# Router logits produced token-major straight into PSUM, and filler matmuls placed in the PE stream at phase boundaries

A Trainium2 kernel in raw Bass, reviewed for correctness before it was run.

## The reference

~~~python
import numpy as np
import jax
import jax.numpy as jnp
def _softmax(x, axis=-1):
    return jax.nn.softmax(x, axis=axis)
def _gelu(x):
    return jax.nn.gelu(x, approximate=True)
def _silu(x):
    return jax.nn.silu(x)
def _sigmoid(x):
    return jax.nn.sigmoid(x)
def _layernorm(x, axis=-1, eps=1e-05):
    m = jnp.mean(x, axis=axis, keepdims=True)
    v = jnp.var(x, axis=axis, keepdims=True)
    return (x - m) / jnp.sqrt(v + eps)
def _scatter_add(tgt, idx, src, axis=0):
    return tgt.at[idx].add(src)
def _segment_sum(src, seg, n):
    return jax.ops.segment_sum(src, seg, n)
kernel_name = 'mk_macaron_d1_jaxref_r8_b718cc'
def setup_inputs(seed: int=0):
    np.random.seed(seed)
    _w = jnp.asarray
    def _L0_attn_setup():
        import jax, jax.numpy as jnp
        import numpy as np
        import math
        D_MODEL = 128
        N_HEADS = 16
        D_HEAD = D_MODEL // N_HEADS
        MAX_SEQ_LEN = 256
        BASE = 10000.0
        def _rope_tables(L):
            pos = jnp.arange(L, dtype=jnp.float32)[:, None]
            freqs = jnp.exp(-math.log(BASE) * jnp.arange(0, D_HEAD, 2, dtype=jnp.float32) / D_HEAD)
            angles = pos * freqs
            return (jnp.sin(angles), jnp.cos(angles))
        def _apply_rope(x, sin, cos):
            s = sin[None, :, None, :]
            c = cos[None, :, None, :]
            x_even, x_odd = (x[..., ::2], x[..., 1::2])
            rot_even = x_even * c - x_odd * s
            rot_odd = x_even * s + x_odd * c
            return jnp.stack([rot_even, rot_odd], axis=-1).reshape(x.shape)
        key = jax.random.key(seed)
        k0, k1, k2, k3, k4 = jax.random.split(key, 5)
        B, L = (2, 256)
        scale = 1.0 / math.sqrt(D_MODEL)
        return {'x': jax.random.normal(k0, (B, L, D_MODEL), dtype=jnp.float32), 'W_q': jax.random.normal(k1, (D_MODEL, D_MODEL), dtype=jnp.float32) * scale, 'W_k': jax.random.normal(k2, (D_MODEL, D_MODEL), dtype=jnp.float32) * scale, 'W_v': jax.random.normal(k3, (D_MODEL, D_MODEL), dtype=jnp.float32) * scale, 'W_o': jax.random.normal(k4, (D_MODEL, D_MODEL), dtype=jnp.float32) * scale}
    _L0_attn_in = _L0_attn_setup()
    def _L0_ffn_setup():
        import jax, jax.numpy as jnp
        import numpy as np
        B, S, H, F, E = (1, 256, 128, 256, 8)
        def _swiglu(x, wg, wu, wd):
            return jax.nn.silu(x @ wg.T) * (x @ wu.T) @ wd.T
        key = jax.random.key(seed)
        ks = jax.random.split(key, 8)
        sc = 1.0 / np.sqrt(H)
        scf = 1.0 / np.sqrt(F)
        return {'hidden_states': jax.random.normal(ks[0], (B, S, H), jnp.float32), 'gate_w': jax.random.normal(ks[1], (E, H), jnp.float32) * sc, 'shared_gate': jax.random.normal(ks[2], (F, H), jnp.float32) * sc, 'shared_up': jax.random.normal(ks[3], (F, H), jnp.float32) * sc, 'shared_down': jax.random.normal(ks[4], (H, F), jnp.float32) * scf, 'r_gate': jax.random.normal(ks[5], (E, F, H), jnp.float32) * sc, 'r_up': jax.random.normal(ks[6], (E, F, H), jnp.float32) * sc, 'r_down': jax.random.normal(ks[7], (E, H, F), jnp.float32) * scf}
    _L0_ffn_in = _L0_ffn_setup()
    _d = {'L0_attn_x': _L0_attn_in['x'], 'L0_attn_W_q': _L0_attn_in['W_q'], 'L0_attn_W_k': _L0_attn_in['W_k'], 'L0_attn_W_v': _L0_attn_in['W_v'], 'L0_attn_W_o': _L0_attn_in['W_o'], 'L0_ffn_gate_w': _L0_ffn_in['gate_w'], 'L0_ffn_shared_gate': _L0_ffn_in['shared_gate'], 'L0_ffn_shared_up': _L0_ffn_in['shared_up'], 'L0_ffn_shared_down': _L0_ffn_in['shared_down'], 'L0_ffn_r_gate': _L0_ffn_in['r_gate'], 'L0_ffn_r_up': _L0_ffn_in['r_up'], 'L0_ffn_r_down': _L0_ffn_in['r_down']}
    _x0 = _d['L0_attn_x']
    _d['L0_attn_x'] = jax.random.normal(jax.random.fold_in(jax.random.key(seed), 1), (8, 256, 128), dtype=_x0.dtype)
    del _x0
    return _d
def reference(L0_attn_x, L0_attn_W_q, L0_attn_W_k, L0_attn_W_v, L0_attn_W_o, L0_ffn_gate_w, L0_ffn_shared_gate, L0_ffn_shared_up, L0_ffn_shared_down, L0_ffn_r_gate, L0_ffn_r_up, L0_ffn_r_down):
    def _L0_attn_ref(x, W_q, W_k, W_v, W_o):
        import jax, jax.numpy as jnp
        import numpy as np
        import math
        D_MODEL = 128
        N_HEADS = 16
        D_HEAD = D_MODEL // N_HEADS
        MAX_SEQ_LEN = 256
        BASE = 10000.0
        def _rope_tables(L):
            pos = jnp.arange(L, dtype=jnp.float32)[:, None]
            freqs = jnp.exp(-math.log(BASE) * jnp.arange(0, D_HEAD, 2, dtype=jnp.float32) / D_HEAD)
            angles = pos * freqs
            return (jnp.sin(angles), jnp.cos(angles))
        def _apply_rope(x, sin, cos):
            s = sin[None, :, None, :]
            c = cos[None, :, None, :]
            x_even, x_odd = (x[..., ::2], x[..., 1::2])
            rot_even = x_even * c - x_odd * s
            rot_odd = x_even * s + x_odd * c
            return jnp.stack([rot_even, rot_odd], axis=-1).reshape(x.shape)
        B, L, _ = x.shape
        sin, cos = _rope_tables(L)
        q = (x @ W_q.T).reshape(B, L, N_HEADS, D_HEAD)
        k = (x @ W_k.T).reshape(B, L, N_HEADS, D_HEAD)
        v = (x @ W_v.T).reshape(B, L, N_HEADS, D_HEAD)
        q = _apply_rope(q, sin, cos)
        k = _apply_rope(k, sin, cos)
        scores = jnp.einsum('blhd,bshd->bhls', q, k) / math.sqrt(D_HEAD)
        weights = jax.nn.softmax(scores, axis=-1)
        out = jnp.einsum('bhls,bshd->blhd', weights, v).reshape(B, L, D_MODEL)
        return out @ W_o.T
    def _L0_ffn_ref(hidden_states, gate_w, shared_gate, shared_up, shared_down, r_gate, r_up, r_down):
        import jax, jax.numpy as jnp
        import numpy as np
        B, S, H, F, E = (1, 256, 128, 256, 8)
        def _swiglu(x, wg, wu, wd):
            return jax.nn.silu(x @ wg.T) * (x @ wu.T) @ wd.T
        b, s, h = hidden_states.shape
        x = hidden_states.reshape(-1, h)
        shared_out = _swiglu(x, shared_gate, shared_up, shared_down)
        logits = x @ gate_w.T
        top_id = jnp.argmax(logits, axis=-1)
        score = jax.nn.sigmoid(jnp.max(logits, axis=-1))
        xs = x * score[:, None]
        def body(acc, ws):
            wg, wu, wd, e = ws
            xe = jnp.where((top_id == e)[:, None], xs, 0.0)
            return (acc + _swiglu(xe, wg, wu, wd), None)
        acc0 = jnp.zeros_like(x)
        routed_out, _ = jax.lax.scan(body, acc0, (r_gate, r_up, r_down, jnp.arange(E)))
        return (shared_out + routed_out).reshape(b, s, h)
    x = L0_attn_x
    x = x + 0.5 * _L0_ffn_ref(_layernorm(x, axis=-1), L0_ffn_gate_w, L0_ffn_shared_gate, L0_ffn_shared_up, L0_ffn_shared_down, L0_ffn_r_gate, L0_ffn_r_up, L0_ffn_r_down)
    x = x + _L0_attn_ref(_layernorm(x, axis=-1), L0_attn_W_q, L0_attn_W_k, L0_attn_W_v, L0_attn_W_o)
    x = x + 0.5 * _L0_ffn_ref(_layernorm(x, axis=-1), L0_ffn_gate_w, L0_ffn_shared_gate, L0_ffn_shared_up, L0_ffn_shared_down, L0_ffn_r_gate, L0_ffn_r_up, L0_ffn_r_down)
    return x
_drawn_inputs = setup_inputs
def setup_inputs(seed=0):
    import zlib
    import numpy as np
    out = dict(_drawn_inputs(seed))
    spreads = {}
    factors = {}
    for name, (base, spread) in spreads.items():
        noise = np.random.default_rng([zlib.crc32(name.encode()), seed]).standard_normal(out[name].shape)
        drawn = base * np.exp(spread * noise) if base else spread * noise
        out[name] = jnp.asarray(drawn.astype(out[name].dtype))
    for name, factor in factors.items():
        out[name] = (out[name] * factor).astype(out[name].dtype)
    return out
~~~

## The kernel before

This version passed the check below.

Parts that the change does not touch are left out, as marked.

~~~python
from contextlib import ExitStack
import concourse.bass as bass
from concourse import mybir
from concourse.alu_op_type import AluOpType as ALU
import numpy as np
ACT = mybir.ActivationFunctionType
AX = mybir.AxisListType
F32 = mybir.dt.float32
BF16 = mybir.dt.bfloat16
I32 = mybir.dt.int32
U32 = mybir.dt.uint32
P = 128
D = 128
B, L = 8, 256
H, DH = 16, 8
F = 256
E = 8
N = B * L
TILES = N // P
CHUNK = 4
CHUNKS = TILES // CHUNK
SLOT_TILES = TILES + E - 1
LOAD = 4
LOADS = -(-SLOT_TILES // LOAD)
ROW = D + 1
EPS = 1e-5
KROWS = 64
MCOL = 6 * DH
QUADS = H // 4
def build(nc, x_in, wqkv_in, wo_in, wgate_in, shgu_in, shdn_in, rgu_in, rdn_in, tab_in, tabb_in, out):
    ctx = ExitStack()
    with ctx:
        def sb(name, shape, dt):
            return ctx.enter_context(nc.sbuf_tensor(name, shape, dt))
        def sem(name):
            return ctx.enter_context(nc.semaphore(name))
        def sems(name, n):
            return [sem(f"{name}{i}") for i in range(n)]
        x = sb("x", [P, TILES, D], F32)
        wqkv = sb("wqkv", [D, 3 * D], F32)
        wo = sb("wo", [D, D], F32)
        wgate = sb("wgate", [D, 32], F32)
        shgu = sb("shgu", [D, 2 * F], F32)
        shdn = sb("shdn", [P, 2, D], F32)
        rgu = sb("rgu", [D, E * 2 * F], F32)
        rdn = sb("rdn", [P, E * 2 * D], F32)
        tab = sb("tab", [P, TAB_COLS], F32)
        tabb = sb("tabb", [P, TABB_COLS], BF16)
        ident = tab[:, 0:P]
        cos = tab[:, P:P + 2 * DH].rearrange("p (t n) -> p t n", t=2)
        sin = tab[:, P + 2 * DH:P + 4 * DH].rearrange("p (t n) -> p t n", t=2)
        o = P + 4 * DH
        steps128 = tab[:, o:o + 16]
        before = tab[:, o + 16:o + 80].rearrange("p (e f) -> p e f", e=E)
        eminus8 = tab[:, o + 80:o + 88]
        tile_no = tab[:, o + 88:o + 88 + SLOT_TILES]
        token_no = tab[:, o + 88 + SLOT_TILES:o + 88 + SLOT_TILES + TILES]
        spare_no = tab[:, o + 88 + SLOT_TILES + TILES:TAB_COLS]
        identb = tabb[:, 0:P]
        upper = tabb[:, P:2 * P]
        onesb = tabb[:, 2 * P:3 * P]
        stats = sb("stats", [P, TILES, 6], F32)
        meanvar = sb("meanvar", [P, TILES, 2], F32)
        rstd = sb("rstd", [P, TILES], F32)
        neghalf = sb("neghalf", [P, TILES], F32)
        xn = sb("xn", [P, TILES, D], F32)
        xnT = sb("xnT", [D, N], F32)
        lgT = sb("lgT", [P, 512], F32)
        lg = sb("lg", [P, TILES, E], F32)
        top = sb("top", [P, TILES], F32)
        is_top = sb("is_top", [P, TILES, E], F32)
        first_top = sb("first_top", [P, TILES], F32)
        onehot = sb("onehot", [P, TILES, E], F32)
        onehotb = sb("onehotb", [P, TILES, E], BF16)
        tanh_half = sb("tanh_half", [P, TILES], F32)
        score = sb("score", [P, TILES], F32)
        table_use = sb("table_use", [P, 3], F32)
        over = sb("over", [P, E, 16], F32)
        etiles = sb("etiles", [P, E], F32)
        etb = sb("etb", [P, E, E], F32)
        estart128 = sb("estart128", [P, E], F32)
        eend = sb("eend", [P, E], F32)
        slot8 = sb("slot8", [P, TILES, E], F32)
        slotf = sb("slotf", [P, TILES], F32)
# ... lines 85 to 99 left out
        xs_dram = nc.dram_tensor("xs_sorted", (SLOT_TILES * P, ROW), F32, kind="Internal").ap()
        xs_slots = xs_dram.rearrange("(j p) d -> p j d", p=P)
        y_dram = nc.dram_tensor("y_by_token", (N + SLOT_TILES * P, D), F32, kind="Internal").ap()
# ... lines 103 to 116 left out
        negmax = sb("negmax", [P, 2, 2, H], F32)
        mrem = sb("mrem", [P, 2, H // 2], F32)
        probs = sb("probs", [P, 8, 2 * L], F32)
        pvs = sb("pvs", [P, 2, L], F32)
        rden = sb("rden", [P, 16, 2], F32)
        oatt = sb("oatt", [P, 2, D], F32)
        oT = sb("oT", [D, L], F32)
        bank = [ctx.enter_context(nc.psum_tensor(f"bank{i}", [P, 512], F32)) for i in range(8)]
        work, sbank, stbank, pvbank = bank[0:2], bank[2:4], bank[4:7], bank[7]
        x_loaded = sems("x_loaded", CHUNKS)
        gate_loaded = sem("gate_loaded")
        tab_loaded, shw_loaded, rw_loaded, aw_loaded = (sem(n) for n in ("tab_loaded", "shw_loaded", "rw_loaded", "aw_loaded"))
        consts_set, slots_set, slots_cleared = sem("consts_set"), sem("slots_set"), sem("slots_cleared")
        ln_stats, ln_rstd, xn_ready = sem("ln_stats"), sem("ln_rstd"), sem("xn_ready")
        xT_filled, xT_copied = sem("xT_filled"), sem("xT_copied")
        lgT_filled, lgT_copied, lg_filled, lg_copied = (sem(n) for n in ("lgT_filled", "lgT_copied", "lg_filled", "lg_copied"))
        top_ready, tanh_ready, score_ready, onehot_ready = (sem(n) for n in ("top_ready", "tanh_ready", "score_ready", "onehot_ready"))
        rank_filled, slot_ready, xs_ready, scattered = (sem(n) for n in ("rank_filled", "slot_ready", "xs_ready", "scattered"))
        expert_ready = sem("expert_ready")
        sg_filled, su_filled, ssilu, sh_ready, sy_filled, sy_added = (sem(n) for n in ("sg_filled", "su_filled", "ssilu", "sh_ready", "sy_filled", "sy_added"))
        xg_loaded = sems("xg_loaded", LOADS)
        gT_filled, gT_copied, gu_filled, rsilu, rh_ready = (sem(n) for n in ("gT_filled", "gT_copied", "gu_filled", "rsilu", "rh_ready"))
        hT_filled, hT_copied, ry_filled, ys_ready = (sem(n) for n in ("hT_filled", "hT_copied", "ry_filled", "ys_ready"))
        y_scattered, y_loaded = sem("y_scattered"), sems("y_loaded", CHUNKS)
        ffn_added, out_stored = sem("ffn_added"), sem("out_stored")
        dve_step, pool_step = sem("dve_step"), sem("pool_step")
        uses = ["qa", "ka", "qkv0", "qkv1", "back", "mb", "qb", "kb", "oT", "wo", "xT", "ma"]
        lag = dict(qa=1, ka=1, qkv0=2, qkv1=2, back=-1, mb=0, qb=1, kb=1, oT=-1, wo=-1, xT=3, ma=1)
        filled = {n: sem("filled_" + n) for n in uses}
        emptied = {n: sem("emptied_" + n) for n in uses}
        a_stats, a_rstd, a_xn = sem("a_stats"), sem("a_rstd"), sem("a_xn")
        roped, rotated, part1, rem_ready, part2, part3, vx_ready = (sem(n) for n in ("roped", "rotated", "part1", "rem_ready", "part2", "part3", "vx_ready"))
        s_filled, s_reduced, m_split = sem("s_filled"), sem("s_reduced"), sem("m_split")
        st_filled, exp_done, pv_done, pv_copied = sem("st_filled"), sem("exp_done"), sem("pv_done"), sem("pv_copied")
        o_ready = sem("o_ready")
        class Steps:
            def __init__(self, eng, s):
                self.eng, self.s, self.n = eng, s, 0
            def link(self, ins):
                ins.then_inc(self.s, 1)
                self.n += 1
                self.eng.wait_ge(self.s, self.n)
        HH = H // 2
        AHEAD = 4
        class Turn:
# ... lines 162 to 165 left out
            def unit(self, n):
                k = n + H - HH + AHEAD
                b, half, k = (self.i + k // H, k % H // HH, k % HH)
                return (b, half, k) if 0 <= b < B else None
            def early(self, late):
                c = self.i - late - (B - CHUNKS + 1)
                return c if 0 <= c < CHUNKS - 1 else None
        EARLY_TURNED = (2, 4, 10)
        def st_bank(i, h):
            return (H * i + h) % 3
        def attention(turn):
            for i in range(-3, B + 1):
# ... lines 178 to 183 left out
        def _(sp):
            xv = x_in.rearrange("(c i p) d -> c p i d", p=P, i=CHUNK)
            sp.dma_start(x[:, 0:CHUNK, :], xv[0]).then_inc(x_loaded[0], 16)
            sp.dma_start(tab[:], tab_in).then_inc(tab_loaded, 16)
            sp.dma_start(tabb[:], tabb_in).then_inc(tab_loaded, 16)
            sp.dma_start(wgate[:], wgate_in).then_inc(gate_loaded, 16)
            for c in range(1, CHUNKS):
                sp.dma_start(x[:, c * CHUNK:(c + 1) * CHUNK, :], xv[c]).then_inc(x_loaded[c], 16)
            sp.dma_start(shgu[:], shgu_in).then_inc(shw_loaded, 16)
            sp.dma_start(shdn[:], shdn_in).then_inc(shw_loaded, 16)
# ... lines 194 to 199 left out
            for n in range(2):
# ... lines 201 to 210 left out
                for c in range(CHUNKS):
                    sp.dma_start(yg[:, c * CHUNK:(c + 1) * CHUNK, :], yv[c]).then_inc(y_loaded[c], 16)
            ov = out.rearrange("(c i p) d -> c p i d", p=P, i=CHUNK)
            for c in range(CHUNKS):
                sp.wait_ge(ffn_added, TILES + (c + 1) * CHUNK)
                sp.dma_start(ov[c], x[:, c * CHUNK:(c + 1) * CHUNK, :]).then_inc(out_stored, 16)
            sp.wait_ge(out_stored, 16 * CHUNKS)
        @block.gpsimd
# ... lines 219 to 338 left out
        def _(act):
            a = nc.scalar
            def copy_chunk(n, c):
                act.wait_ge(xT_filled, n * CHUNKS + c + 1)
                a.copy(xnT[:, c * 512:(c + 1) * 512], bank[2 + c % 2][:]).then_inc(xT_copied, 1)
            def ffn(n):
                for c in range(CHUNKS - 1 if n else 0, CHUNKS):
                    copy_chunk(n, c)
                def silu(c):
# ... lines 348 to 350 left out
                    for k in range(2):
                        ins = a.activation(sgate[:, k, :], bank[2 + k][:], ACT.Silu)
                        ins.then_inc(ssilu, 1)
                act.wait_ge(top_ready, n + 1)
                a.activation(tanh_half[:], top[:], ACT.Tanh, scale=0.5).then_inc(tanh_ready, 1)
                act.wait_ge(score_ready, n + 1)
                for i in range(TILES):
# ... lines 358 to 363 left out
                def copy_gT(j):
                    act.wait_ge(gT_filled, r + j + 1)
                    a.copy(xgT[:, j % 2, :], bank[j % 2][:, 0:P]).then_inc(gT_copied, 1)
                def turn(j, u, has):
                    if has(1):
                        act.wait_ge(gu_filled, r + j + 2)
                        if r + j + 1 >= 2:
                            act.wait_ge(rh_ready, r + j)
                        a.activation(rsg[:, 1 - u, :], bank[3 - u][:, 0:F], ACT.Silu).then_inc(rsilu, 1)
                    if has(3):
                        copy_gT(j + 3)
                    if has(0):
                        act.wait_ge(hT_filled, r + j + 1)
                        if r + j >= 2:
                            act.wait_ge(ry_filled, r + j - 1)
                        a.copy(rhT[:, u, :, :].rearrange("p k s -> p (k s)"), bank[4 + u][:, 0:2 * P]).then_inc(hT_copied, 1)
                copy_gT(0)
                copy_gT(1)
                routed(turn)
            def turn(T):
# ... lines 384 to 396 left out
                def copy_queries(name):
# ... lines 398 to 400 left out
                    a.copy(qT[w][:, h0:h0 + 4, :].rearrange("p r s -> p (r s)"),
                        work[uses.index(name) % 2][:].bitcast(BF16)).then_inc(emptied[name], 1)
                def part(t, rows, src, into, ready, done):
                    act.wait_ge(ready, 2 * (i + 2) + t + 1)
                    if ready is rotated and i >= 0:
# ... lines 406 to 447 left out
        def _(dve):
            v_ = nc.vector
            st = Steps(dve, dve_step)
            def normalise(o_, x_, mv, r_):
                return v_.tensor_scalar(o_, x_, mv, r_, ALU.subtract, ALU.mult)
            def moments(n, c):
                if n == 0:
                    dve.wait_ge(x_loaded[c], 16)
                else:
                    dve.wait_ge(emptied["wo"], 2 * c + 2)
                for i in range(c * CHUNK, (c + 1) * CHUNK):
                    ins = v_.bn_stats(stats[:, i, :], x[:, i, :])
                st.link(ins)
                for i in range(c * CHUNK, (c + 1) * CHUNK):
                    ins = v_.bn_aggr(meanvar[:, i, :], stats[:, i, :])
                ins.then_inc(ln_stats, 1)
            def normalise_chunk(n, c):
                dve.wait_ge(ln_rstd, n * CHUNKS + c + 1)
                for i in range(c * CHUNK, (c + 1) * CHUNK):
                    ins = normalise(xn[:, i, :], x[:, i, :], meanvar[:, i, 0:1], rstd[:, i:i + 1])
                    ins.then_inc(xn_ready, 1)
            def ffn(n):
                for c in range(CHUNKS - 1 if n else 0, CHUNKS):
                    if n or c:
                        moments(n, c)
                    if c and not n:
                        normalise_chunk(n, c - 1)
                normalise_chunk(n, CHUNKS - 1)
                dve.wait_ge(lgT_filled, n + 1)
                v_.tensor_copy(lgT[:], bank[7][:]).then_inc(lgT_copied, 1)
                dve.wait_ge(lg_filled, n + 1)
                src = bank[0][:].rearrange("p (c g k) -> p g c k", c=4, g=4)[:, :, :, 0:E]
                st.link(v_.tensor_copy(lg[:].rearrange("p (g c) e -> p g c e", g=4), src))
                lg_all = lambda a_: a_[:].unsqueeze(2).to_broadcast([P, TILES, E])
                v_.tensor_reduce(top[:], lg[:], AX.X, ALU.max).then_inc(top_ready, 1)
                dve.wait_ge(top_ready, n + 1)
                st.link(v_.tensor_tensor(is_top[:], lg[:], lg_all(top), ALU.is_equal))
                em8 = eminus8.unsqueeze(1).to_broadcast([P, TILES, E])
                st.link(v_.tensor_tensor(is_top[:], is_top[:], em8, ALU.mult))
                st.link(v_.tensor_reduce(first_top[:], is_top[:], AX.X, ALU.min))
                st.link(v_.tensor_tensor(onehot[:], em8, lg_all(first_top), ALU.is_equal))
                v_.tensor_copy(onehotb[:], onehot[:]).then_inc(onehot_ready, 1)
                dve.wait_ge(tanh_ready, n + 1)
                v_.tensor_scalar(score[:], tanh_half[:], 0.5, 0.5, ALU.mult, ALU.add).then_inc(score_ready, 1)
                def shared_hidden(c):
                    k0 = n * CHUNKS + c
                    dve.wait_ge(ssilu, 2 * k0 + 2)
                    if k0 >= 2:
                        dve.wait_ge(sy_filled, k0 - 1)
                    for k in range(2):
                        dve.wait_ge(su_filled, 2 * k0 + k + 1)
                        ins = v_.tensor_tensor(sh[:, c % 2, k, :], sgate[:, k, :], bank[4 + k][:], ALU.mult)
                    ins.then_inc(sh_ready, 1)
                def shared_add(c):
                    dve.wait_ge(sy_filled, n * CHUNKS + c + 1)
                    s = slice(c * CHUNK, (c + 1) * CHUNK)
                    xc = x[:, s, :].rearrange("p i d -> p (i d)")
                    v_.scalar_tensor_tensor(out=xc, in0=bank[6][:], scalar=0.5, in1=xc, op0=ALU.mult, op1=ALU.add).then_inc(sy_added, 1)
                dve.wait_ge(rank_filled, n + 1)
                rank = bank[7][:, 0:(TILES + 1) * E].rearrange("p (i e) -> p i e", e=E)
                st.link(v_.tensor_tensor(over[:], rank[:, TILES, :].unsqueeze(2).to_broadcast([P, E, 16]),
                                         steps128.unsqueeze(1).to_broadcast([P, E, 16]), ALU.is_gt))
                st.link(v_.tensor_reduce(etiles[:], over[:], AX.X, ALU.add))
                st.link(v_.tensor_tensor(etb[:], before, etiles[:].unsqueeze(1).to_broadcast([P, E, E]), ALU.mult))
                st.link(v_.tensor_reduce(estart128[:], etb[:], AX.X, ALU.add))
                st.link(v_.tensor_tensor(slot8[:], rank[:, 0:TILES, :], estart128[:].unsqueeze(1).to_broadcast([P, TILES, E]), ALU.add))
                st.link(v_.tensor_tensor(slot8[:], slot8[:], onehot[:], ALU.mult))
                st.link(v_.tensor_reduce(slotf[:], slot8[:], AX.X, ALU.add))
                v_.tensor_copy(slot[:], slotf[:]).then_inc(slot_ready, 1)
                st.link(v_.scalar_tensor_tensor(out=eend[:], in0=estart128[:], scalar=1.0 / P, in1=etiles[:], op0=ALU.mult, op1=ALU.add))
                st.link(v_.tensor_tensor(ended[:], eend[0:1, :].unsqueeze(1).to_broadcast([1, SLOT_TILES, E]),
                                         tile_no[0:1, :].unsqueeze(2).to_broadcast([1, SLOT_TILES, E]), ALU.is_le))
                st.link(v_.tensor_reduce(expertf[:], ended[:], AX.X, ALU.add))
                st.link(v_.tensor_scalar(expertf[:], expertf[:], float(E - 1), None, ALU.min))
                v_.tensor_copy(expert[:], expertf[:]).then_inc(expert_ready, 1)
                shared_hidden(0)
# ... lines 524 to 528 left out
                def turn(j, u, has):
                    if has(1):
                        dve.wait_ge(rsilu, r + j + 2)
                        if r + j >= 1:
                            dve.wait_ge(hT_filled, r + j)
                        v_.tensor_tensor(rh[:, 1 - u, :], rsg[:, 1 - u, :], bank[3 - u][:, F:2 * F], ALU.mult).then_inc(rh_ready, 1)
                    if has(-1):
                        dve.wait_ge(ry_filled, r + j)
                        v_.tensor_copy(ys[:, j - 1, :], bank[6 + (1 - u)][:, 0:D]).then_inc(ys_ready, 1)
                routed(turn)
                if n:
                    add_experts(n, 0, TILES)
            def add_experts(n, i0, i1):
                if i0 == 0:
                    dve.wait_ge(sy_added, CHUNKS * (n + 1))
                while i0 < i1:
                    i = min(i1, (i0 // CHUNK + 1) * CHUNK)
                    dve.wait_ge(y_loaded[i0 // CHUNK], 16 * (n + 1))
                    v_.scalar_tensor_tensor(out=x[:, i0:i, :], in0=yg[:, i0:i, :], scalar=0.5, in1=x[:, i0:i, :],
                                            op0=ALU.mult, op1=ALU.add).then_inc(ffn_added, i - i0)
                    i0 = i
            def turn(T):
# ... lines 551 to 557 left out
                def maxima(b, half, k):
# ... lines 559 to 561 left out
                    v_.tensor_reduce(negmax[:, w, t, h0 + 2 * pair:h0 + 2 * pair + 2], sbank[k % 2][:].rearrange("p (a s) -> p a s", a=2),
                                     AX.X, ALU.max, negate=True).then_inc(s_reduced, 1)
                def rope(t):
                    name = f"qkv{t}"
# ... lines 566 to 609 left out
                for n in range(H):
# ... lines 611 to 636 left out
                    if n == 15 and T.nx2:
                        dve.wait_ge(a_xn, 2 * (i + 2) + 2)
                        moments_of(4, u)
            st.link(v_.memset(xg[:], 0.0))
            moments(0, 0)
            dve.wait_ge(tab_loaded, 32)
            v_.tensor_copy(xg[:, :, D].bitcast(I32), spare_no).then_inc(slots_set, 1)
            v_.tensor_copy(spare[:], spare_no)
            v_.tensor_copy(xs[:, :, D].bitcast(I32), token_no)
            ffn(0)
            attention(turn)
            ffn(1)
        @block.tensor
        def _(pe):
            t_ = nc.tensor
            def mm(o_, l, r, start=True, stop=True, **k):
                return t_.matmul(o_, l, r, start=start, stop=stop, **k)
            def turn_chunk(n, c):
                pe.wait_ge(xn_ready, (n * CHUNKS + c + 1) * CHUNK)
                if c >= 2:
                    pe.wait_ge(xT_copied, n * CHUNKS + c - 1)
                for i in range(CHUNK):
                    ins = t_.transpose(bank[2 + c % 2][:, i * P:(i + 1) * P], xn[:, c * CHUNK + i, :], ident)
                ins.then_inc(xT_filled, 1)
            def logits(n, c):
                if n == 0 and c == 0:
                    pe.wait_ge(gate_loaded, 16)
                pe.wait_ge(xT_copied, n * CHUNKS + c + 1)
                return mm(bank[7][32 * c:32 * c + 32, :], wgate[:], xnT[:, c * 512:(c + 1) * 512])
            def ffn(n):
                if n == 0:
                    pe.wait_ge(tab_loaded, 32)
                else:
                    pe.wait_ge(emptied["wo"], B)
                    pe.wait_ge(exp_done, 16 * B)
                for c in range(CHUNKS):
                    if c:
                        logits(n, c - 1)
                    if n == 0 or c == CHUNKS - 1:
                        turn_chunk(n, c)
                logits(n, CHUNKS - 1).then_inc(lgT_filled, 1)
                pe.wait_ge(lgT_copied, n + 1)
                for c in range(4):
                    ins = t_.transpose(bank[0][:, c * P:(c + 1) * P], lgT[:, c * P:(c + 1) * P], ident)
                ins.then_inc(lg_filled, 1)
                def shared_gate(c, halves=range(2)):
                    k0 = n * CHUNKS + c
                    if k0:
                        pe.wait_ge(ssilu, 2 * k0)
                    for k in halves:
                        ins = mm(bank[2 + k][:], shgu[:, k * P:(k + 1) * P], xnT[:, c * 512:(c + 1) * 512])
                    if k:
                        ins.then_inc(sg_filled, 1)
                def shared_up(c):
                    k0 = n * CHUNKS + c
                    if k0:
                        pe.wait_ge(sh_ready, k0)
                    for k in range(2):
                        mm(bank[4 + k][:], shgu[:, F + k * P:F + (k + 1) * P], xnT[:, c * 512:(c + 1) * 512]).then_inc(su_filled, 1)
                def shared_down(c):
                    k0 = n * CHUNKS + c
                    pe.wait_ge(sh_ready, k0 + 1)
                    if k0:
                        pe.wait_ge(sy_added, k0)
                    for i in range(CHUNK):
                        for k in range(2):
                            ins = mm(bank[6][:, i * P:(i + 1) * P], sh[:, c % 2, k, i * P:(i + 1) * P], shdn[:, k, :],
                                     start=(k == 0), stop=(k == 1))
                    ins.then_inc(sy_filled, 1)
# ... lines 706 to 708 left out
                pe.wait_ge(onehot_ready, n + 1)
                rank = bank[7][:, 0:(TILES + 1) * E]
                oh = onehotb[:]
                mm(rank[:, 0:TILES * E], upper, oh.rearrange("p i e -> p (i e)"), stop=False, skip_group_check=True)
                for i in range(TILES):
                    w = TILES - i
                    ins = mm(rank[:, (i + 1) * E:].rearrange("p (i e) -> p i e", e=E), onesb,
                             oh[:, i:i + 1, :].to_broadcast([P, w, E]), start=False, stop=(i == TILES - 1), skip_group_check=True)
                ins.then_inc(rank_filled, 1)
                shared_gate(0, [1])
                shared_up(0)
                for c in range(1, CHUNKS):
                    shared_gate(c)
                    shared_down(c - 1)
                    shared_up(c)
                    if c == 2:
                        pe.wait_ge(expert_ready, n + 1)
                        pe.load(expert_regs, expert[0:1, :])
                        experts = [t_.snap(r_, min_val=0, max_val=E - 1) for r_ in expert_regs]
                shared_down(CHUNKS - 1)
                r = n * SLOT_TILES
                if n == 0:
                    pe.wait_ge(rw_loaded, 32)
                def turn_g(j):
                    if j % LOAD == 0 or j < 2:
                        pe.wait_ge(xg_loaded[j // LOAD], 16 * (n + 1))
                    if r + j >= 2:
                        pe.wait_ge(gT_copied, r + j - 1)
                    t_.transpose(bank[j % 2][:, 0:P], xg[:, j, 0:D], ident).then_inc(gT_filled, 1)
                def turn(j, u, has):
                    if has(1):
                        pe.wait_ge(gT_copied, r + j + 2)
                        if r + j >= 1:
                            pe.wait_ge(rh_ready, r + j)
                        mm(bank[3 - u][:], xgT[:, 1 - u, :], rgu[:, bass.ds(experts[j + 1] * (2 * F), 2 * F)]).then_inc(gu_filled, 1)
                    if has(3):
                        turn_g(j + 3)
                    if has(0):
                        pe.wait_ge(rh_ready, r + j + 1)
                        for k in range(2):
                            ins = t_.transpose(bank[4 + u][:, k * P:(k + 1) * P], rh[:, u, k * P:(k + 1) * P], ident)
                        ins.then_inc(hT_filled, 1)
                    if has(-1):
# ... lines 752 to 755 left out
                        for k in range(2):
                            ins = mm(bank[6 + v][:, 0:D], rhT[:, v, k, :], rdn[:, bass.ds(experts[j - 1] * (2 * D) + k * D, D)], start=(k == 0), stop=(k == 1))
                        ins.then_inc(ry_filled, 1)
                turn_g(0)
                turn_g(1)
                routed(turn)
            def turn(T):
                i, u, v = T.i, T.u, T.v
                def work_bank(name):
                    at = uses.index(name)
                    for back in range(2, 3 * len(uses), 2):
                        before_ = uses[(at - back) % len(uses)]
                        seq = i - (back - at + len(uses) - 1) // len(uses) + lag[before_]
                        if 0 <= seq < B:
                            pe.wait_ge(emptied[before_], seq + 1)
                            break
                    return work[at % 2]
                def turn_parts(name):
                    w = u if name == "mb" else v
                    q, h0 = int(name[0] == "k"), 0 if name[1] == "a" else HH
                    to = work_bank(name)[:].bitcast(BF16)
                    for pair in range(4):
                        for t in range(2):
# ... lines 779 to 792 left out
                def scores_t(h):
# ... lines 794 to 797 left out
                    for k in range(2):
                        ins = mm(stbank[st_bank(i, h)][:, k * L:(k + 1) * L], kT[u][:, h // 2, h % 2, k * P:(k + 1) * P], qT[u][:, h // 2, :])
                    ins.then_inc(st_filled, 1)
                def values(b, k):
# ... lines 802 to 807 left out
                    for c in range(2):
                        for g in range(4):
                            h = 4 * k + g
                            ins = mm(pvbank[32 * g:32 * g + 32, f_ * L:(f_ + 1) * L], vx[b % 2][:, c, h, :],
                                     probs[:, h % 8, c * L:(c + 1) * L], start=(s2 == 0 and c == 0), stop=(s2 == 1 and c == 1))
                    ins.then_inc(pv_done, 1)
                def project(t):
                    w = work_bank(f"qkv{t}")
                    if t == 0:
                        pe.wait_ge(emptied["xT"], i + 3)
                    mm(w[:, 0:3 * D], xnT2[:, u, t * P:(t + 1) * P], wqkv[:]).then_inc(filled[f"qkv{t}"], 1)
                def turn_back():
                    w = work_bank("back")
                    pe.wait_ge(pv_copied, i)
                    for c in range(4):
                        ins = t_.transpose(w[:, c * P:(c + 1) * P], pvs[:, c % 2, (c // 2) * P:(c // 2 + 1) * P], ident)
                    ins.then_inc(filled["back"], 1)
                def turn_out():
                    w = work_bank("oT")
                    pe.wait_ge(emptied["back"], i)
                    for t in range(2):
                        ins = t_.transpose(w[:, t * P:(t + 1) * P], oatt[:, t, :], ident)
                    ins.then_inc(filled["oT"], 1)
                def project_out():
                    w = work_bank("wo")
                    pe.wait_ge(emptied["oT"], i)
                    for t in range(2):
                        ins = mm(w[:, t * P:(t + 1) * P], oT[:, t * P:(t + 1) * P], wo[:])
                    ins.then_inc(filled["wo"], 1)
                def turn_normalised():
                    w = work_bank("xT")
                    pe.wait_ge(a_xn, 2 * (i + 3) + 2)
                    for t in range(2):
                        ins = t_.transpose(w[:, t * P:(t + 1) * P], xn2[:, v, t, :], ident)
                    ins.then_inc(filled["xT"], 1)
                for n in range(H):
                    if i == B and n in EARLY_TURNED:
                        pe.wait_ge(s_reduced, H * B)
                        turn_chunk(1, EARLY_TURNED.index(n))
                    if T.e:
                        scores_t(n)
                    if T.unit(n):
                        scores(*T.unit(n))
                    if n == 0 and T.m:
                        pe.wait_ge(part3, 2 * (i + 1) + 2)
                        turn_parts("qa")
                    if n == 1 and T.m:
                        pe.wait_ge(part3, 2 * (i + 1) + 2)
                        turn_parts("ka")
                    if n == 3 and T.pr:
                        project(0)
                    if n == 3 and T.f:
                        values(i - 1, 3)
                    if n == 3 and T.pr:
# ... lines 862 to 864 left out
                    if n == 6 and T.e:
                        pe.wait_ge(m_split, 2 * i + 2)
                        turn_parts("mb")
                        values(i, 0)
                    if n == 7 and T.m:
                        turn_parts("qb")
                    if n == 8 and T.m:
                        turn_parts("kb")
                    if n == 9 and T.e:
                        values(i, 1)
                    if n == 10 and T.f:
                        turn_out()
                    if n == 12 and T.f:
                        project_out()
                    if n == 14 and T.nx:
                        turn_normalised()
                    if n == 15 and T.m:
                        pe.wait_ge(m_split, 2 * (i + 1) + 1)
                        turn_parts("ma")
                    if n == 15 and T.e:
                        values(i, 2)
            expert_regs = [pe.alloc_register(f"expert{k}") for k in range(SLOT_TILES)]
            ffn(0)
            pe.wait_ge(aw_loaded, 32)
            for s_ in (gT_copied, rh_ready, hT_copied, ys_ready):
                pe.wait_ge(s_, SLOT_TILES)
            attention(turn)
            ffn(1)
TAB_COLS = P + 4 * DH + 88 + 2 * SLOT_TILES + TILES
TABB_COLS = 3 * P
def tables():
    f = np.float32
    freqs = np.exp((-np.log(10000.0)).astype(f) * np.arange(0, DH, 2, dtype=f) / f(DH)).astype(f)
    angle = (np.arange(L, dtype=f)[:, None] * freqs).astype(f)
    by_tile = lambda a: a.reshape(2, P, DH).transpose(1, 0, 2).reshape(P, 2 * DH)
    cos = by_tile(np.repeat(np.cos(angle), 2, axis=1))
    sin = by_tile(np.stack([-np.sin(angle), np.sin(angle)], axis=-1))
    row = lambda a: np.tile(np.asarray(a, f).reshape(1, -1), (P, 1))
    tab = np.concatenate([np.eye(P, dtype=f), cos, sin, row(np.arange(16) * P), row(np.tril(np.full((E, E), P), -1)),
                          row(np.arange(E) - E), row(np.arange(SLOT_TILES)),
                          np.arange(N + SLOT_TILES * P, dtype=f).reshape(-1, P).T], axis=1)
    tabb = np.concatenate([np.eye(P), np.triu(np.ones((P, P)), 1), np.ones((P, P))], axis=1)
    return np.ascontiguousarray(tab, f), tabb
def kernel(L0_attn_x, L0_attn_W_q, L0_attn_W_k, L0_attn_W_v, L0_attn_W_o, L0_ffn_gate_w, L0_ffn_shared_gate,
           L0_ffn_shared_up, L0_ffn_shared_down, L0_ffn_r_gate, L0_ffn_r_up, L0_ffn_r_down):
    import ml_dtypes
    import concourse.bacc as bacc
    from concourse.bass_utils import run_bass_kernel_spmd as run
    tab, tabb = tables()
    gate = np.zeros((D, 32), np.float32)
    gate[:, 0:E] = np.transpose(L0_ffn_gate_w)
    cols = lambda *a: np.concatenate([np.transpose(w) for w in a], axis=1)
    two = np.concatenate([np.transpose(L0_ffn_r_gate, (2, 0, 1)), np.transpose(L0_ffn_r_up, (2, 0, 1))], axis=2)
    arrays = {
        "x": np.reshape(L0_attn_x, (N, D)),
        "wqkv": cols(L0_attn_W_q, L0_attn_W_k, L0_attn_W_v),
        "wo": np.transpose(L0_attn_W_o),
        "wgate": gate,
        "shgu": cols(L0_ffn_shared_gate, L0_ffn_shared_up),
        "shdn": np.transpose(np.reshape(np.transpose(L0_ffn_shared_down), (2, P, D)), (1, 0, 2)),
        "rgu": np.reshape(two, (D, E * 2 * F)),
        "rdn": np.reshape(np.transpose(np.reshape(L0_ffn_r_down, (E, D, 2, P)), (3, 0, 2, 1)), (P, E * 2 * D)),
        "tab": tab,
        "tabb": tabb.astype(ml_dtypes.bfloat16),
    }
    arrays = {k: np.ascontiguousarray(v) for k, v in arrays.items()}
    nc = bacc.Bacc("TRN2", target_bir_lowering=False, num_devices=1)
    aps = [nc.dram_tensor("in_" + k, v.shape, mybir.dt.from_np(v.dtype), kind="ExternalInput").ap() for k, v in arrays.items()]
    out = nc.dram_tensor("out_x", (N, D), F32, kind="ExternalOutput").ap()
    build(nc, *aps, out)
    r = run(nc, [{"in_" + k: v for k, v in arrays.items()}], core_ids=[0])
    return np.reshape(r.results[0]["out_x"], (B, L, D))
~~~

## The change

The gate projection now uses each normalised token tile as the stationary operand and the 8-column gate weight as the moving one. The logits therefore land token-major in bank 7, and the vector engine reads them there without the copy, the four transposes and the second copy. Short runs of bf16 products against the identity, whose results nobody reads, are added where the tensor engine would otherwise wait, so that its clock stays at the high rate. They write banks meant to be free at those points: bank 6 at the start, bank 7 around the routed experts and the attention prologue, and bank 3 beside the early transposes of the second FFN.

~~~diff
--- before.py
+++ after.py
@@ -38,9 +38,9 @@
             return [sem(f"{name}{i}") for i in range(n)]
         x = sb("x", [P, TILES, D], F32)
         wqkv = sb("wqkv", [D, 3 * D], F32)
         wo = sb("wo", [D, D], F32)
-        wgate = sb("wgate", [D, 32], F32)
+        wgate = sb("wgate", [D, E], F32)
         shgu = sb("shgu", [D, 2 * F], F32)
         shdn = sb("shdn", [P, 2, D], F32)
         rgu = sb("rgu", [D, E * 2 * F], F32)
         rdn = sb("rdn", [P, E * 2 * D], F32)
@@ -64,10 +64,8 @@
         rstd = sb("rstd", [P, TILES], F32)
         neghalf = sb("neghalf", [P, TILES], F32)
         xn = sb("xn", [P, TILES, D], F32)
         xnT = sb("xnT", [D, N], F32)
-        lgT = sb("lgT", [P, 512], F32)
-        lg = sb("lg", [P, TILES, E], F32)
         top = sb("top", [P, TILES], F32)
         is_top = sb("is_top", [P, TILES, E], F32)
         first_top = sb("first_top", [P, TILES], F32)
         onehot = sb("onehot", [P, TILES, E], F32)
@@ -128,9 +126,9 @@
         tab_loaded, shw_loaded, rw_loaded, aw_loaded = (sem(n) for n in ("tab_loaded", "shw_loaded", "rw_loaded", "aw_loaded"))
         consts_set, slots_set, slots_cleared = sem("consts_set"), sem("slots_set"), sem("slots_cleared")
         ln_stats, ln_rstd, xn_ready = sem("ln_stats"), sem("ln_rstd"), sem("xn_ready")
         xT_filled, xT_copied = sem("xT_filled"), sem("xT_copied")
-        lgT_filled, lgT_copied, lg_filled, lg_copied = (sem(n) for n in ("lgT_filled", "lgT_copied", "lg_filled", "lg_copied"))
+        lg_filled = sem("lg_filled")
         top_ready, tanh_ready, score_ready, onehot_ready = (sem(n) for n in ("top_ready", "tanh_ready", "score_ready", "onehot_ready"))
         rank_filled, slot_ready, xs_ready, scattered = (sem(n) for n in ("rank_filled", "slot_ready", "xs_ready", "scattered"))
         expert_ready = sem("expert_ready")
         sg_filled, su_filled, ssilu, sh_ready, sy_filled, sy_added = (sem(n) for n in ("sg_filled", "su_filled", "ssilu", "sh_ready", "sy_filled", "sy_added"))
@@ -472,17 +470,14 @@
                         moments(n, c)
                     if c and not n:
                         normalise_chunk(n, c - 1)
                 normalise_chunk(n, CHUNKS - 1)
-                dve.wait_ge(lgT_filled, n + 1)
-                v_.tensor_copy(lgT[:], bank[7][:]).then_inc(lgT_copied, 1)
                 dve.wait_ge(lg_filled, n + 1)
-                src = bank[0][:].rearrange("p (c g k) -> p g c k", c=4, g=4)[:, :, :, 0:E]
-                st.link(v_.tensor_copy(lg[:].rearrange("p (g c) e -> p g c e", g=4), src))
+                lg = bank[7][:, 0:TILES * E].rearrange("p (i e) -> p i e", e=E)
                 lg_all = lambda a_: a_[:].unsqueeze(2).to_broadcast([P, TILES, E])
-                v_.tensor_reduce(top[:], lg[:], AX.X, ALU.max).then_inc(top_ready, 1)
+                v_.tensor_reduce(top[:], lg, AX.X, ALU.max).then_inc(top_ready, 1)
                 dve.wait_ge(top_ready, n + 1)
-                st.link(v_.tensor_tensor(is_top[:], lg[:], lg_all(top), ALU.is_equal))
+                st.link(v_.tensor_tensor(is_top[:], lg, lg_all(top), ALU.is_equal))
                 em8 = eminus8.unsqueeze(1).to_broadcast([P, TILES, E])
                 st.link(v_.tensor_tensor(is_top[:], is_top[:], em8, ALU.mult))
                 st.link(v_.tensor_reduce(first_top[:], is_top[:], AX.X, ALU.min))
                 st.link(v_.tensor_tensor(onehot[:], em8, lg_all(first_top), ALU.is_equal))
@@ -650,8 +645,11 @@
         def _(pe):
             t_ = nc.tensor
             def mm(o_, l, r, start=True, stop=True, **k):
                 return t_.matmul(o_, l, r, start=start, stop=stop, **k)
+            def idle_products(count, to):
+                for _ in range(count):
+                    mm(to[:, 0:3 * P], identb, tabb[:])
             def turn_chunk(n, c):
                 pe.wait_ge(xn_ready, (n * CHUNKS + c + 1) * CHUNK)
                 if c >= 2:
                     pe.wait_ge(xT_copied, n * CHUNKS + c - 1)
@@ -661,25 +659,24 @@
             def logits(n, c):
                 if n == 0 and c == 0:
                     pe.wait_ge(gate_loaded, 16)
                 pe.wait_ge(xT_copied, n * CHUNKS + c + 1)
-                return mm(bank[7][32 * c:32 * c + 32, :], wgate[:], xnT[:, c * 512:(c + 1) * 512])
+                for i in range(c * CHUNK, (c + 1) * CHUNK):
+                    ins = mm(bank[7][:, i * E:(i + 1) * E], xnT[:, i * P:(i + 1) * P], wgate[:])
+                return ins
             def ffn(n):
                 if n == 0:
                     pe.wait_ge(tab_loaded, 32)
+                    idle_products(10, bank[6])
                 else:
                     pe.wait_ge(emptied["wo"], B)
                     pe.wait_ge(exp_done, 16 * B)
                 for c in range(CHUNKS):
                     if c:
                         logits(n, c - 1)
                     if n == 0 or c == CHUNKS - 1:
                         turn_chunk(n, c)
-                logits(n, CHUNKS - 1).then_inc(lgT_filled, 1)
-                pe.wait_ge(lgT_copied, n + 1)
-                for c in range(4):
-                    ins = t_.transpose(bank[0][:, c * P:(c + 1) * P], lgT[:, c * P:(c + 1) * P], ident)
-                ins.then_inc(lg_filled, 1)
+                logits(n, CHUNKS - 1).then_inc(lg_filled, 1)
                 def shared_gate(c, halves=range(2)):
                     k0 = n * CHUNKS + c
                     if k0:
                         pe.wait_ge(ssilu, 2 * k0)
@@ -725,8 +722,9 @@
                         pe.wait_ge(expert_ready, n + 1)
                         pe.load(expert_regs, expert[0:1, :])
                         experts = [t_.snap(r_, min_val=0, max_val=E - 1) for r_ in expert_regs]
                 shared_down(CHUNKS - 1)
+                idle_products((28, 20)[n], bank[7])
                 r = n * SLOT_TILES
                 if n == 0:
                     pe.wait_ge(rw_loaded, 32)
                 def turn_g(j):
@@ -842,8 +840,9 @@
                     ins.then_inc(filled["xT"], 1)
                 for n in range(H):
                     if i == B and n in EARLY_TURNED:
                         pe.wait_ge(s_reduced, H * B)
+                        idle_products(8, bank[3])
                         turn_chunk(1, EARLY_TURNED.index(n))
                     if T.e:
                         scores_t(n)
                     if T.unit(n):
@@ -876,8 +875,10 @@
                         turn_out()
                     if n == 12 and T.f:
                         project_out()
                     if n == 14 and T.nx:
+                        if i in (-2, -1):
+                            idle_products((20, 10)[i + 2], bank[7])
                         turn_normalised()
                     if n == 15 and T.m:
                         pe.wait_ge(m_split, 2 * (i + 1) + 1)
                         turn_parts("ma")
@@ -887,8 +888,9 @@
             ffn(0)
             pe.wait_ge(aw_loaded, 32)
             for s_ in (gT_copied, rh_ready, hT_copied, ys_ready):
                 pe.wait_ge(s_, SLOT_TILES)
+            idle_products(60, bank[7])
             attention(turn)
             ffn(1)
 TAB_COLS = P + 4 * DH + 88 + 2 * SLOT_TILES + TILES
 TABB_COLS = 3 * P
@@ -910,17 +912,15 @@
     import ml_dtypes
     import concourse.bacc as bacc
     from concourse.bass_utils import run_bass_kernel_spmd as run
     tab, tabb = tables()
-    gate = np.zeros((D, 32), np.float32)
-    gate[:, 0:E] = np.transpose(L0_ffn_gate_w)
     cols = lambda *a: np.concatenate([np.transpose(w) for w in a], axis=1)
     two = np.concatenate([np.transpose(L0_ffn_r_gate, (2, 0, 1)), np.transpose(L0_ffn_r_up, (2, 0, 1))], axis=2)
     arrays = {
         "x": np.reshape(L0_attn_x, (N, D)),
         "wqkv": cols(L0_attn_W_q, L0_attn_W_k, L0_attn_W_v),
         "wo": np.transpose(L0_attn_W_o),
-        "wgate": gate,
+        "wgate": np.transpose(L0_ffn_gate_w),
         "shgu": cols(L0_ffn_shared_gate, L0_ffn_shared_up),
         "shdn": np.transpose(np.reshape(np.transpose(L0_ffn_shared_down), (2, P, D)), (1, 0, 2)),
         "rgu": np.reshape(two, (D, E * 2 * F)),
         "rdn": np.reshape(np.transpose(np.reshape(L0_ffn_r_down, (E, D, 2, P)), (3, 0, 2, 1)), (P, E * 2 * D)),
~~~

## The check

The check is the build for the chip, then a run in the instruction-level simulator with its race detector on. The run must end, and the outputs must be finite and agree with the reference within bounds. The ways it can end:

A. it passes
B. a data race: two accesses to the same memory (SBUF, PSUM or DRAM) that nothing orders, a PSUM bank conflict among them
C. a semaphore race: a wait that different increments can meet, or an increment or clear that is not ordered with a wait and can change what the wait sees
D. deadlock or hang: instructions wait on each other for ever, whether the build finds the cycle, the simulator stops, or the run times out
E. NaN or inf turns up in an output or on the way
F. wrong values: finite, but they differ from the reference by more than the check allows
G. a read of memory that was never written or still holds another tile's data, or an access out of bounds
H. the build refuses the kernel: no space, an operand or instruction that the hardware rules do not allow, or a check of the builder such as low-precision accumulation
I. the chip stops the program with an error

## The review, before the run

**Router path, safe.**
- `mm(bank[7][:, i * E:(i + 1) * E], xnT[:, i * P:(i + 1) * P], wgate[:])` contracts over D and gives [128 tokens, 8]. Sixteen tiles fill columns 0 to 127, which matches `rearrange("p (i e) -> p i e", e=E)`.
- Each product is its own start/stop group on separate columns. A later start clears the bank's written bits but not its data, as the Trainium skill page on PSUM states. `shared_down` already relies on this in bank 6.
- `lg_filled` rises once per FFN, on the last product. DVE waits for `n + 1`.
- The next PE write to bank 7 is the rank product behind `pe.wait_ge(onehot_ready, n + 1)`. That increment follows the `is_top` read through the `st.link` chain, so the PSUM reads are finished.
- `is_top` takes one PSUM input and one SBUF input. The host array for `wgate` is now [128, 8], matching the tile.
- Removing `lgT_copied` leaves bank 2 covered by the `xT_copied` wait in `logits(n, 3)`. Banks 0 and 1 are covered by the `emptied` chain.

**Filler operands, safe.** `identb` is [128, 128] and `tabb[:]` is [128, 384]. Both are bf16 and covered by `tab_loaded` at 32. The output is 384 fp32 columns, inside one bank. Repeated PE writes to one place stay in PE order.

**Filler destinations.**
- Bank 6 at the start of `ffn(0)`: no reader before `sy_filled`. Safe.
- Bank 7 after `shared_down(CHUNKS - 1)`: the rank readers precede `expert_ready`, which PE waited for at `c == 2`. Safe.
- Bank 7 with 60 products after `ffn(0)`: `ys_ready >= SLOT_TILES` covers the last expert reads. Safe.
- Bank 7 at `i in (-2, -1)`: `values` first runs at turn 0, so no pv group is open. Safe.
- Bank 3 at `i == B`, n = 2, 4, 10: doubtful.

**Bank 3, worked through.** `turn_chunk(1, c)` writes `bank[2 + c % 2]`, so chunks 0, 1 and 2 use banks 2, 3 and 2. The filler always writes bank 3.

At n = 2 and n = 4 the wait `s_reduced >= 128` frees bank 3 from the score maxima, and no other reader is pending. At n = 4, after the filler, the chunk 1 transposes fill bank 3 and `xT_filled` reaches 6. ACT then reads that bank in `a.copy(xnT[...], bank[2 + c % 2][:])` and raises `xT_copied` to 6.

At n = 10 the filler writes bank 3 columns 0 to 383 again. The only wait directly before it is `s_reduced`, long satisfied. The wait inside `turn_chunk(1, 2)` comes after the filler and asks for only 4 + 2 - 1 = 5, which covers chunk 0 in bank 2. The wait that protects bank 3, `xT_copied >= 6`, stands in `turn_chunk(1, 3)` in `ffn(1)`.

Between n = 4 and n = 10 in turn 8 there are no score, query or projection steps. `turn_back` sits in the omitted lines near n = 5. For i = 8 its `work_bank("back")` resolves to `emptied["oT"] >= 7`, from the previous turn. Its other wait is `pv_copied >= 8`.

So the overwrite is ordered only if ACT performs the pv copy and issues it after its chunk 1 copy. If DVE does it, or ACT copies pv first, nothing orders the PE write with the ACT read. PE issues values, then chunk 1, then `turn_back`, so a pv copy before chunk 1 is the natural order. An early overwrite would also put identity-table data into `xnT` for chunk 1.

**Counts and deadlock.** The change only removes waits and adds no new one. `Steps.n` tracks its own count, so dropping a link is consistent.

**Numerics.** It is the same fp32 contraction over 128 terms with the operand roles swapped. An argmax flip at a near tie is a small risk.

Least trusted place: `idle_products(8, bank[3])` at n = 10 of the last attention turn.

Chances: A 31%, B 58%, C 1%, D 2%, E 1%, F 4%, G 1%, H 2%, I 0%.

Forecast: B

## The result

The version failed with a data race.

~~~text
PsumBankConflict: PSUM bank conflict (core 0): Activation READ(bank3) and the earlier PE WRITE(bank3) both use PSUM bank 3, partitions 0-31, and nothing orders them: the earlier instruction is PE instruction #1511 and engine Activation is only synchronized with PE instructions through #1499. Two engines may not access one 2048-byte PSUM bank within the same 32-partition quadrant at the same time, reads included and whether or not their bytes overlap (here partitions 0-127 on PE and 0-127 on Activation): the bank is one single-ported RAM per partition and the hardware does not arbitrate. On trn2 the NEFF runs to completion and NRT reports TRAINIUM_NC_ERROR_TYPE_PSUM_COLLISION (NRT_EXEC_COMPLETED_WITH_ERR, code 1004), a colliding read can return corrupted data and a colliding Activation or DVE write is mostly dropped; measured for every pairing of a PE write, an Activation read or write and a DVE read or write in one block, clean across quadrants and across banks. Order the two with a semaphore wait, or put them on different banks. (neuron-cc's scheduler fences such pairs, in a pass concourse does not run; Tile serializes the accesses to each PSUM bank.)
Prior Instruction I-5643 :  PE Matmult out=[dt.float32@bank3_set:[[512, 128], [1, 384]]] in=[dt.bfloat16@tabb_set:[[384, 128], [1, 384]], dt.bfloat16@tabb_set:[[384, 128], [1, 128]]] start_tensor_calc=True stop_tensor_calc=True tile_size=(128, 128) tile_position=(0, 0) 
Current Instruction I-1690 : ACT TensorCopy wait:S[xT_filled]>=6 out=[dt.float32@xnT_set+512:[[2048, 128], [1, 512]]] in=[dt.float32@bank3_set:[[512, 128], [1, 512]]]  update:S[xT_copied]++1
~~~

## The repair

A later version passed the same check. Against the failing version:

~~~diff
--- before.py
+++ after.py
@@ -664,18 +664,19 @@
                     ins = mm(bank[7][:, i * E:(i + 1) * E], xnT[:, i * P:(i + 1) * P], wgate[:])
                 return ins
             def ffn(n):
                 if n == 0:
                     pe.wait_ge(tab_loaded, 32)
                     idle_products(10, bank[6])
                 else:
                     pe.wait_ge(emptied["wo"], B)
                     pe.wait_ge(exp_done, 16 * B)
+                    idle_products(6, bank[4])
                 for c in range(CHUNKS):
                     if c:
                         logits(n, c - 1)
                     if n == 0 or c == CHUNKS - 1:
                         turn_chunk(n, c)
                 logits(n, CHUNKS - 1).then_inc(lg_filled, 1)
                 def shared_gate(c, halves=range(2)):
                     k0 = n * CHUNKS + c
                     if k0:
@@ -835,19 +836,20 @@
                 def turn_normalised():
                     w = work_bank("xT")
                     pe.wait_ge(a_xn, 2 * (i + 3) + 2)
                     for t in range(2):
                         ins = t_.transpose(w[:, t * P:(t + 1) * P], xn2[:, v, t, :], ident)
                     ins.then_inc(filled["xT"], 1)
                 for n in range(H):
                     if i == B and n in EARLY_TURNED:
                         pe.wait_ge(s_reduced, H * B)
-                        idle_products(8, bank[3])
+                        if n == EARLY_TURNED[0]:
+                            idle_products(8, bank[2])
                         turn_chunk(1, EARLY_TURNED.index(n))
                     if T.e:
                         scores_t(n)
                     if T.unit(n):
                         scores(*T.unit(n))
                     if n == 0 and T.m:
                         pe.wait_ge(part3, 2 * (i + 1) + 2)
                         turn_parts("qa")
                     if n == 1 and T.m:
~~~

## Which parts matter

Each of these was run through the same check:

- only the part of the repair at lines 673 to 673 (from `for c in range(CHUNKS):`) of the failing version: failed with a data race, as before
- only the part of the repair at lines 844 to 844 (from `idle_products(8, bank[3])`) of the failing version: passed the check

## Why

**The fault.** The line is `idle_products(8, bank[3])`, which stands under `if i == B and n in EARLY_TURNED:`, with `EARLY_TURNED = (2, 4, 10)`. It therefore runs three times in the last attention turn, always into bank 3. The transposes that follow it alternate: `turn_chunk` writes `bank[2 + c % 2]`, so chunk 0 goes to bank 2, chunk 1 to bank 3 and chunk 2 to bank 2.

**Order of events.** `ffn(0)` leaves `xT_filled` at 4. Chunk 0 at n = 2 makes it 5, and chunk 1 at n = 4 makes it 6. The Activation copy of chunk 1 waits for 1 * 4 + 1 + 1 = 6, reads all 512 columns of bank 3 and writes `xnT` from column 512. That is the instruction in the tool's message, `wait:S[xT_filled]>=6` with `xnT_set+512`.

That wait orders the copy after the last chunk 1 transpose, and so after the fillers at n = 2 and n = 4, which precede it in PE order. The only later run of this filler is the one at n = 10, so the reported write #1511 belongs to it. The gap from #1499 to #1511 is 12, which fits four transposes of `turn_back` and then eight fillers. The call of `turn_back` is on a left-out line, so that split is a reading.

Before the n = 10 filler, PE waits for `s_reduced` at `H * B`, which was already met at n = 2. The wait inside `turn_chunk(1, 2)` comes after the filler and asks `xT_copied` for 4 + 2 - 1 = 5, which covers chunk 0 in bank 2. The wait that covers bank 3 is `xT_copied >= 6`. PE first asks for it in `logits(1, 1)` of `ffn(1)`, and again in `turn_chunk(1, 3)`. The filler jumps ahead of both. In the simulated run the filler write came before the read.

The data are lost as well. `identb` times `tabb[:]` gives `tabb` itself in columns 0 to 383. A copy that comes after the filler takes three of chunk 1's four tiles from that table.

**The repair.** The part at line 844 passes alone. It puts the filler under `if n == EARLY_TURNED[0]:` and sends it to bank 2. At n = 2 the `s_reduced` wait has freed both score banks, and chunk 0's transposes follow the filler in PE order. The copy that waits for `xT_filled >= 5` is therefore ordered behind both. No filler then writes bank 2 or 3 while a chunk awaits its copy. This removes the overwrite as well as the report, so it is a cure.

By the code, the guard is what matters and not the move to bank 2:
- Bank 3 at n = 2 alone would also be ordered (not run).
- Bank 2 at all three steps would write over chunk 0 at n = 4, with no wait on its copy (not run).

The added `idle_products(6, bank[4])` in `ffn(1)` has nothing to do with the fault. With that part alone the kernel failed as before. The new router path and the fillers in banks 6 and 7 stand unchanged in the version that passes.

**Not settled.** The Activation steps between its waits are left out, so how late its copy of chunk 1 comes is not shown. The first report also ends the evidence: what the output would have been was not run.

## On a chip

Yes, unless the copy happens to end before the filler starts. Where the two overlap in time, the Trainium skill's PSUM page gives a PE write against a ScalarE read in one bank and quadrant as an unarbitrated collision, ending in status 1004 with mostly wrong data in the read. By the code, a filler that lands wholly before the copy would also replace three tiles of chunk 1 with table data, even without a collision.

## The review in hindsight

The review named the line, the step and the letter. The deciding step mapped each chunk to its bank and then asked which wait protects bank 3: "The wait that protects bank 3, `xT_copied >= 6`, stands in `turn_chunk(1, 3)` in `ffn(1)`." It noted that the nearer wait comes after the filler and asks only for 5, for bank 2. The tool's wait for 6 and its `xnT_set+512` are the copy it predicted, and its remark on table data in `xnT` agrees with the simulated order.

The review also looked for an indirect order through `pv_copied` in `turn_back`. That depends on left-out lines, so it rightly stayed a condition there. The 31% for a pass is in line with that doubt. The other filler places and the router path, which it called safe, appear unchanged in a version that passed.

## What to carry to other kernels

A dummy matmul is a real PSUM write: before placing one, find the last reader of that bank at every trip on which it runs, not only at the first. Where real writes alternate between two banks and a filler stays on one, check the trip on which the filler's bank holds data still to be copied. A wait that stands after the filler, or covers only the other bank, does not protect it. The Trainium skill's PSUM page makes the unit of care the bank and quadrant, reads included.
